# A change to a kernel

A Trainium2 kernel in raw Bass. Each change is traced through the code before it is run; then its result is given, and at the end why.

## The reference

~~~python
import numpy as np
import jax
import jax.numpy as jnp
def _softmax(x, axis=-1):
    return jax.nn.softmax(x, axis=axis)
def _gelu(x):
    return jax.nn.gelu(x, approximate=True)
def _silu(x):
    return jax.nn.silu(x)
def _sigmoid(x):
    return jax.nn.sigmoid(x)
def _layernorm(x, axis=-1, eps=1e-05):
    m = jnp.mean(x, axis=axis, keepdims=True)
    v = jnp.var(x, axis=axis, keepdims=True)
    return (x - m) / jnp.sqrt(v + eps)
def _scatter_add(tgt, idx, src, axis=0):
    return tgt.at[idx].add(src)
def _segment_sum(src, seg, n):
    return jax.ops.segment_sum(src, seg, n)
kernel_name = 'mk_seq_preln_d1_jaxref_r4_f75eec'
def setup_inputs(seed: int=0):
    np.random.seed(seed)
    _w = jnp.asarray
    def _L0_attn_setup():
        import jax, jax.numpy as jnp
        import numpy as np
        D_IN = 256
        D_OUT = 256
        key = jax.random.key(seed)
        kx, kq, kk, kv = jax.random.split(key, 4)
        x = jax.random.normal(kx, (4, 512, D_IN), dtype=jnp.float32)
        s = 1.0 / np.sqrt(D_IN)
        Wq = jax.random.uniform(kq, (D_IN, D_OUT), jnp.float32, -s, s)
        Wk = jax.random.uniform(kk, (D_IN, D_OUT), jnp.float32, -s, s)
        Wv = jax.random.uniform(kv, (D_IN, D_OUT), jnp.float32, -s, s)
        return {'x': x, 'Wq': Wq, 'Wk': Wk, 'Wv': Wv}
    _L0_attn_in = _L0_attn_setup()
    def _L0_ffn_setup():
        import jax, jax.numpy as jnp
        import numpy as np
        B, S, H = (2, 512, 256)
        E_ROUTED = 8
        TOP_K = 2
        I = 512
        key = jax.random.key(seed)
        ks = jax.random.split(key, 9)
        s = 0.02
        return {'x': jax.random.normal(ks[0], (B, S, H), dtype=jnp.float32), 'shared_gate': jax.random.normal(ks[1], (I, H), dtype=jnp.float32) * s, 'shared_up': jax.random.normal(ks[2], (I, H), dtype=jnp.float32) * s, 'shared_down': jax.random.normal(ks[3], (H, I), dtype=jnp.float32) * s, 'gate_w': jax.random.normal(ks[4], (E_ROUTED, H, I), dtype=jnp.float32) * s, 'up_w': jax.random.normal(ks[5], (E_ROUTED, H, I), dtype=jnp.float32) * s, 'down_w': jax.random.normal(ks[6], (E_ROUTED, I, H), dtype=jnp.float32) * s, 'router_w': jax.random.normal(ks[7], (E_ROUTED, H), dtype=jnp.float32) * s, 'routing_bias': jnp.zeros((E_ROUTED,), dtype=jnp.float32)}
    _L0_ffn_in = _L0_ffn_setup()
    _d = {'L0_attn_x': _L0_attn_in['x'], 'L0_attn_Wq': _L0_attn_in['Wq'], 'L0_attn_Wk': _L0_attn_in['Wk'], 'L0_attn_Wv': _L0_attn_in['Wv'], 'L0_ffn_shared_gate': _L0_ffn_in['shared_gate'], 'L0_ffn_shared_up': _L0_ffn_in['shared_up'], 'L0_ffn_shared_down': _L0_ffn_in['shared_down'], 'L0_ffn_gate_w': _L0_ffn_in['gate_w'], 'L0_ffn_up_w': _L0_ffn_in['up_w'], 'L0_ffn_down_w': _L0_ffn_in['down_w'], 'L0_ffn_router_w': _L0_ffn_in['router_w'], 'L0_ffn_routing_bias': _L0_ffn_in['routing_bias']}
    _x0 = _d['L0_attn_x']
    _d['L0_attn_x'] = jax.random.normal(jax.random.fold_in(jax.random.key(seed), 1), (8, 512, 256), dtype=_x0.dtype)
    del _x0
    return _d
def reference(L0_attn_x, L0_attn_Wq, L0_attn_Wk, L0_attn_Wv, L0_ffn_shared_gate, L0_ffn_shared_up, L0_ffn_shared_down, L0_ffn_gate_w, L0_ffn_up_w, L0_ffn_down_w, L0_ffn_router_w, L0_ffn_routing_bias):
    def _L0_attn_ref(x, Wq, Wk, Wv):
        import jax, jax.numpy as jnp
        import numpy as np
        D_IN = 256
        D_OUT = 256
        n = x.shape[1]
        q = jnp.einsum('bnd,de->bne', x, Wq)
        k = jnp.einsum('bnd,de->bne', x, Wk)
        v = jnp.einsum('bnd,de->bne', x, Wv)
        scores = jnp.einsum('bqe,bke->bqk', q, k)
        causal = jnp.tril(jnp.ones((n, n), dtype=bool))
        scores = jnp.where(causal, scores, -jnp.inf)
        attn = jax.nn.softmax(scores / jnp.sqrt(jnp.float32(k.shape[-1])), axis=-1)
        return jnp.einsum('bqk,bke->bqe', attn, v)
    def _L0_ffn_ref(x, shared_gate, shared_up, shared_down, gate_w, up_w, down_w, router_w, routing_bias):
        import jax, jax.numpy as jnp
        import numpy as np
        B, S, H = (2, 512, 256)
        E_ROUTED = 8
        TOP_K = 2
        I = 512
        b, s, h = x.shape
        shared = jnp.einsum('bsi,hi->bsh', jax.nn.silu(jnp.einsum('bsh,ih->bsi', x, shared_gate)) * jnp.einsum('bsh,ih->bsi', x, shared_up), shared_down)
        logits = jnp.einsum('bsh,eh->bse', x, router_w) + routing_bias
        probs = jax.nn.sigmoid(logits)
        scores, indices = jax.lax.top_k(probs, TOP_K)
        scores = scores / jnp.sum(scores, axis=-1, keepdims=True)
        t = b * s
        xf = x.reshape(t, h)
        idx = indices.reshape(t, TOP_K)
        sc = scores.reshape(t, TOP_K)
        w = jnp.zeros((t, E_ROUTED), dtype=x.dtype)
        w = w.at[jnp.arange(t)[:, None], idx].add(sc)
        g = jax.nn.silu(jnp.einsum('th,ehi->tei', xf, gate_w))
        u = jnp.einsum('th,ehi->tei', xf, up_w)
        combined = jnp.einsum('tei,eih,te->th', g * u, down_w, w)
        return shared + combined.reshape(b, s, h)
    x = L0_attn_x
    x = x + _L0_attn_ref(_layernorm(x, axis=-1), L0_attn_Wq, L0_attn_Wk, L0_attn_Wv)
    x = x + _L0_ffn_ref(_layernorm(x, axis=-1), L0_ffn_shared_gate, L0_ffn_shared_up, L0_ffn_shared_down, L0_ffn_gate_w, L0_ffn_up_w, L0_ffn_down_w, L0_ffn_router_w, L0_ffn_routing_bias)
    return x
_drawn_inputs = setup_inputs
def setup_inputs(seed=0):
    import zlib
    import numpy as np
    out = dict(_drawn_inputs(seed))
    spreads = {'L0_ffn_routing_bias': (0.0, 0.8)}
    factors = {'L0_ffn_gate_w': 3.398,
     'L0_ffn_up_w': 3.355,
     'L0_ffn_down_w': 3.355,
     'L0_ffn_router_w': 3.923,
     'L0_ffn_shared_gate': 2.858,
     'L0_ffn_shared_up': 2.692,
     'L0_ffn_shared_down': 2.703}
    for name, (base, spread) in spreads.items():
        noise = np.random.default_rng([zlib.crc32(name.encode()), seed]).standard_normal(out[name].shape)
        drawn = base * np.exp(spread * noise) if base else spread * noise
        out[name] = jnp.asarray(drawn.astype(out[name].dtype))
    for name, factor in factors.items():
        out[name] = (out[name] * factor).astype(out[name].dtype)
    return out
~~~

## The kernel

This version passes the check below. Parts that the changes do not touch are left out, as marked.

~~~python
from contextlib import ExitStack
import concourse.bass as bass
from concourse import mybir
F32 = mybir.dt.float32
F16 = mybir.dt.float16
U8 = mybir.dt.uint8
BF16 = mybir.dt.bfloat16
I32 = mybir.dt.int32
ALU = mybir.AluOpType
ACT = mybir.ActivationFunctionType
X = mybir.AxisListType.X
ds = bass.ds
P = 128
B, S, D = 8, 512, 256
T = B * S
E, TOPK, I = 8, 2, 512
NB = S // P
KD = D // P
KI = I // P
NP = NB * (NB + 1) // 2
TT = 256
HP = P // 2
UNITS = (TOPK * T - E) // HP + E
PAIRS = (TOPK * T // HP - 3 * E) // 4
HALVES = E - 1
# ... lines 26 to 28 left out
SINGLES = (UNITS - 4 * PAIRS - HALVES) // 2
TAB = PAIRS + SINGLES + HALVES
# ... lines 31 to 34 left out
MAT = KD * I
WJ = 3 * MAT
# ... lines 37 to 43 left out
SHARED = T // TT
# ... lines 45 to 47 left out
FIRST_ADDS = (("pair", 0), ("single", 0), ("single", 1), ("pair", 1), ("single", 2), ("single", 3), ("single", 4),
              ("pair", 2))
FIRST_SINGLES, FIRST_HALF = 6, 2
assert UNITS == 4 * PAIRS + 2 * SINGLES + HALVES and PAIRS % 2 == 0
def group_adds(i):
    return (("pair", 2 * i - 1), ("half", i - FIRST_HALF - 1), ("single", i + 3), ("pair", 2 * i))
def added():
    total, after = 0, {}
    for kind, n in [*FIRST_ADDS, *(a for i in range(2, GROUPS) for a in group_adds(i)), ("pair", PAIRS - 1)]:
        if 0 <= n < dict(pair=PAIRS, single=SINGLES, half=HALVES)[kind]:
# ... lines 58 to 71 left out
def wait(eng, sem, value):
    if isinstance(value, int) and value <= 0:
        return
    eng.wait_ge(sem, value)
def gate(eng, sem, value, passed):
# ... lines 77 to 79 left out
    eng.sem_inc(passed, 1)
class Chain:
    def __init__(self, eng, sem, per, run, k=0):
        self.eng, self.sem, self.per, self.run, self.k = eng, sem, per, run, k
# ... lines 84 to 90 left out
def build(nc, x, wq_t, wk_t, wv, w_all, router, bias, out):
    with ExitStack() as ctx:
# ... lines 93 to 95 left out
        def sem(name):
            return ctx.enter_context(nc.semaphore(name))
        rows = nc.dram_tensor("rows", [ROWS, RC], I32, kind="Internal").ap()
        w = sb("w", (E + 1) * 2 * WJ, F16)
        x1 = sb("x1", B * NB * D, F32)
        wm = sb("wm", 2 * KD * D, F16)
        wvs = sb("wvs", 2 * KD * D, F16)
        rw = sb("rw", 2 * KD * E, F16)
# ... lines 104 to 106 left out
        xnrow = sb("xnrow", 2 * NB * D, F16)
        tt = sb("tt", 2 * KD * S, F16)
        v = sb("v", 2 * NB * D, F16)
        xnt = sb("xnt", 2 * KD * S, F16)
        p32 = sb("p32", 2 * S, F32)
        phl = sb("phl", 4 * S, F16)
        ptr = sb("ptr", 2 * NP * P, F16)
        xrow = [sb(f"xrow{k}", NB * RW, F16) for k in range(2)]
        xn2t = sb("xn2t", 2 * KD * S, F16)
        th = sb("th", 2 * 2 * TT, F32)
        h = sb("h", 2 * KI * TT, F16)
        wst = sb("wst", 2 * CH, F32)
        ident = sb("ident", P, BF16)
        maskb = sb("maskb", P, BF16)
        tri = sb("tri", P, F16)
        ones = sb("ones", P, F16)
# ... lines 123 to 147 left out
        mask = sb("mask", NB * E, F16)
        msum = sb("msum", E, F32)
        cum = sb("cum", E, F32)
        cumh = sb("cumh", E, F16)
# ... lines 152 to 163 left out
        h_odd = p32[:, :].bitcast(F16)
# ... lines 165 to 167 left out
        h_s = xnrow
        ht = v
        ysb = (p32, phl[:, :].bitcast(F32))
        aux = wm[:, 0:16 * (1 + E)].bitcast(I32)
        aux_s = wm[:, 16 * (1 + E):24 * (1 + E)].bitcast(I32)
        ysb_s = tt[:, :].bitcast(F32)
        tabs = phl[:, :].bitcast(F32)
        tio, oh, ot = (tabs[:, i * PAIRS * E:(i + 1) * PAIRS * E] for i in range(3))
        tf = tabs[:, 3 * PAIRS * E:3 * PAIRS * E + 16 * E]
        ti = tabs[:, 3 * PAIRS * E + 16 * E:3 * PAIRS * E + 21 * E].bitcast(I32)
        tsum = tabs[:, 3 * PAIRS * E + 21 * E:3 * PAIRS * E + 21 * E + 2 * PAIRS]
# ... lines 179 to 184 stand in the diff
        G, U, Y = [bank[0], bank[2]], [bank[1], bank[3]], bank[4]
        PT0, PT1, PT2 = bank[5], bank[6], bank[7]
        GS, US, YS = bank[6], bank[7], bank[5]
        T_BANK, V_BANK, S_BANK, PV_BANK = (PT0, PT1), (U[0], U[1]), (G[1], PT0, PT1, PT2), (G[0], PT2)
        c_rdy = sem("c_rdy")
        c_dve = sem("c_dve")
        c_pad = sem("c_pad")
        small_in = sem("small_in")
# ... lines 193 to 239 left out
        xs_in = [sem("xs_in0"), sem("xs_in1")]
        ax_in = [sem(f"ax_in{i}") for i in range(4)]
        as_in = [sem(f"as_in{i}") for i in range(4)]
        gs_mm, ds_mm = sem("gs_mm"), sem("ds_mm")
        fs_tanh, fs_h, fs_hi, fs_lo = (sem(f"fs_{n}") for n in ("tanh", "h", "hi", "lo"))
        hs_in = sem("hs_in")
        ys_read = sem("ys_read")
        xh_in = [sem("xh_in0"), sem("xh_in1")]
# ... lines 248 to 253 stand in the diff
        R_STEPS = 13
        LN_STEPS = 6
        T_STEPS, T2_STEPS, T3_STEPS = 20, 28, 26
        ROWS_PER = TOPK * NB * 16
        R_MASK = 7
        AW = 2 * (1 + E)
        def at(q):
            return q * (q + 1) // 2
# ... lines 262 to 292 left out
        LAST_CHUNKS = ((G[1], U[1]), (US, YS))
        def blk(t3):
            return t3.rearrange("p (n d) -> p n d", n=NB)
        def w_ap(j, part, off, n):
            at_ = part * WJ + off
            if isinstance(j, int):
                return w[:, j * (2 * WJ) + at_:j * (2 * WJ) + at_ + n]
            return w[:, :].bitcast(U8)[:, ds(j * (4 * WJ) + 2 * at_, 2 * n)].bitcast(F16)
        PASSES = ((0, 0), (0, 1), (1, 0))
        block = ctx.enter_context(nc.Block())
        @block.sync
        def _(sp):
            def x_load(b):
                if b < B:
                    sp.dma_start(blk(x1[:, b * NB * D:(b + 1) * NB * D]),
                                 x[b * S:(b + 1) * S, :].rearrange("(n p) d -> p n d", p=P)).then_inc(x_in[b], 16)
            def w_load(g):
                if g >= (E + 1) * CHUNKS:
                    return
                wait(sp, w_lo, g - 1)
                sp.dma_start(wst[:, (g % 2) * CH:(g % 2 + 1) * CH],
                             w_all[:, g * CH:(g + 1) * CH]).then_inc(w_in[g % 2], 16)
            def xn_transpose(b):
                if b >= B:
                    return
                if b != 1:
                    wait(sp, s_mm, NB * (1 if b == 2 else b))
# ... lines 320 to 322 left out
            def xn2_transpose(b, h2):
# ... lines 324 to 326 left out
                if h2 == 0:
                    wait(sp, gu_mm, 4 * b - 4)
# ... lines 329 to 333 left out
            def p_transpose(b, q):
                wait(sp, pv_mm, 2 * b)
# ... lines 336 to 340 left out
            def out_base(b):
# ... lines 342 to 344 left out
                sp.dma_start(out[ds(b * S, S), :].rearrange("(n p) d -> p n d", p=P),
                             blk(x1[:, ds(b * (NB * D), NB * D)])).then_inc(out_done, 16)
# ... lines 347 to 433 left out
            def load_pair_rows(row, ring, read):
                slot = ring % 2
                free_rows(read)
                sp.dma_start_transpose(
                    xt[:, slot * 4 * TT:(slot + 1) * 4 * TT].rearrange("p (c r) -> p c r", r=TT),
                    rows[ds(row, TT), 0:D].bitcast(F16)).then_inc(xt_in[slot], 16)
# ... lines 440 to 445 left out
            def load_single_rows(row, slot, read):
                gate(sp, gs_mm, read, sp_past)
                sp.dma_start_transpose(
                    xs_t[:, slot * 4 * P:(slot + 1) * 4 * P].rearrange("p (c r) -> p c r", r=P),
                    rows[ds(row, P), 0:D].bitcast(F16)).then_inc(xs_in[slot], 16)
# ... lines 451 to 457 left out
            def load_half_rows(m):
# ... lines 459 to 461 left out
                sp.dma_start_transpose(
                    xh[:, m % 2 * 4 * P:(m % 2 + 1) * 4 * P].rearrange("p (c r) -> p c r", r=P),
                    rows[ds(half_row(m), P), 0:D].bitcast(F16)).then_inc(xh_in[m % 2], 16)
            def load_half_aux(m):
# ... lines 466 to 469 left out
                sp.dma_start(aux_h[0:HP, m % 2 * (1 + E):(m % 2 + 1) * (1 + E)],
                             rows[ds(half_row(m), HP), D:RC]).then_inc(ah_in[m % 2], 16)
            def hs_transpose(k, slot):
                gate(sp, ds_mm, k - 1, sp_past)
                gate(sp, fs_lo, k + 1, sp_past)
                sp.dma_start_transpose(
                    ht[:, slot * 8 * P:(slot + 1) * 8 * P].rearrange("p (c r) -> p c r", r=P),
                    h_s[:, 0:4 * TT]).then_inc(hs_in, 16)
            def first_groups():
# ... lines 479 to 502 left out
                sp.wait_ge(out_done, 16 * B)
                load_half_rows(0)
            def group(i):
                par = i % 2
                if i + 3 < SINGLES:
                    hs_transpose(i + 3, 1 - par)
                if i + 5 < SINGLES:
                    load_single_rows(single_row(i + 5), 1 - par, i + 4)
                load_pair_rows(pair_row(2 * i + 2), 0, 4 * i + (2 * SHARED + 2))
                load_pair_aux(pair_row(2 * i + 1), 1 + 2 * par, 8 * i - 8 * par, after("pair", 2 * i - 3))
                if i + 4 < SINGLES:
                    load_single_aux(single_row(i + 4), par, 8 * i + (16 - 8 * par), after("single", i + 2))
                load_half_rows(i - 1)
                load_pair_rows(pair_row(2 * i + 3), 1, 4 * i + (2 * SHARED + 4))
                load_pair_aux(pair_row(2 * i + 2), 2 - 2 * par, 8 * i + 8 * par, after("pair", 2 * i - 2))
                load_half_aux(i - 2)
# ... lines 519 to 541 left out
        def _(pool):
# ... lines 543 to 577 left out
            def rstd_of(i, lns, run, rdy, put, per):
# ... lines 579 to 581 left out
                wait(pool, put, run * per)
# ... lines 583 to 603 left out
            def w_low(g):
                j, c = divmod(g, CHUNKS)
                pool.wait_ge(w_hi, g + 1)
                cc.tensor_tensor(w_ap(j, 1, c * CH, CH), wst[:, (g % 2) * CH:(g % 2 + 1) * CH],
                                 w_ap(j, 0, c * CH, CH), ALU.subtract).then_inc(w_lo, 1)
# ... lines 609 to 745 left out
            def group(i):
                y_add(2 * i - 1)
                if 0 <= i - FIRST_HALF - 1 < HALVES:
                    y_add_half(i - FIRST_HALF - 1)
                if i + 3 < SINGLES:
                    y_add_single(i + 3)
                y_add(2 * i)
# ... lines 753 to 769 left out
            pool.wait_ge(out_done, 16 * B)
# ... lines 771 to 778 left out
        def _(act):
            a = nc.scalar
            def copy(o, i, scale=1.0):
                return a.activation(o, i, ACT.Copy, scale=scale)
            def w_scale(g):
                piece = wst[:, (g % 2) * CH:(g % 2 + 1) * CH]
                act.wait_ge(w_in[g % 2], 16 * (g // 2 + 1))
                copy(piece, piece, WS).then_inc(w_scaled, 1)
            def w_high(g):
# ... lines 788 to 794 left out
                copy(w_ap(j, 0, c * CH, CH), wst[:, (g % 2) * CH:(g % 2 + 1) * CH]).then_inc(w_hi, 1)
            def xn_normalise(b):
# ... lines 797 to 801 left out
                wait(act, xn_lo, b - 1)
# ... lines 803 to 806 left out
            def xn_high(b):
# ... lines 808 to 810 left out
                wait(act, xnt_in, 16 * b - 16)
                copy(xnrow[:, :].rearrange("p (n c) -> p n c", n=NB)[:, :, 0:D], blk(xn32[:, :])).then_inc(xn_hi, 1)
            def gate_fn(t):
                return (ACT.Silu, 0.0, 1.0 / WS) if by_silu(t) else (ACT.Tanh, 0.0, 0.5 / WS)
            def tanh(t, half):
# ... lines 816 to 818 left out
                wait(act, f_lo, t * 2 - 2 + half + 1)
                a.activation(th[:, half * 512:(half + 1) * 512], G[half][:, :], *gate_fn(t)).then_inc(f_tanh, 1)
            def split_h(t, half):
# ... lines 822 to 827 left out
                wait(act, dn_mm, t * 2 - (4 if shared else 2) + half + 1)
                copy((h_of_tile(t) if shared else h)[:, half * 512:(half + 1) * 512],
                     th[:, half * 512:(half + 1) * 512]).then_inc(f_hi, 1)
            def ffn_half(t, half):
                tanh(t, half)
                split_h(t, half)
            def t_high(b, m):
# ... lines 835 to 839 left out
                wait(act, s_mm, b * NB)
                copy(tt[:, m * S:(m + 1) * S], T_BANK[m][:, :]).then_inc(t_hi, 1)
            def v_high(b, m):
# ... lines 843 to 845 left out
                wait(act, pv_mm, 2 * b)
                copy(v[:, m * S:(m + 1) * S], V_BANK[m][:, :]).then_inc(v_hi, 1)
            def exp_of(b, q):
                n = (q + 1) * P
                act.wait_ge(s_nm, NB * b + q + 1)
                if q == 0:
                    wait(act, sum_dve, 2 * b)
# ... lines 853 to 855 left out
            def p_high(b, q):
                act.wait_ge(s_exp, NB * b + q + 1)
                wait(act, pt_in[q], 16 * b)
                copy(p_part(q, 0), S_BANK[q][:, 0:(q + 1) * P]).then_inc(p_hi, 1)
# ... lines 860 to 868 left out
            def xn2_normalise(b, h2):
# ... lines 870 to 872 left out
                else:
                    wait(act, xn2_lo, 2 * b)
# ... lines 875 to 890 left out
            def last_xn2_t_high(k):
                act.wait_ge(x7_mm, 2)
                act.wait_ge(s_mm, NB * B)
                copy(xnt4[:, :, k, :], bank3(XN_BANK[k])).then_inc(x7_hi, 1)
            def first_xn_high(k):
                act.wait_ge(xn0_mm, 2)
                copy(xnt4[:, :, k, :], bank3(XN_BANK[k])).then_inc(xn0_hi, 1)
            def wv_high():
                act.wait_ge(wv_in, 16)
                copy(wvs[:, 0:KD * D], tt[:, 0:1024].bitcast(F32), WS).then_inc(wv_hi, 1)
            def router_high():
                act.wait_ge(small_in, 32)
                copy(rw[:, 0:KD * E], tt[:, 1024:1024 + 2 * KD * E].bitcast(F32), WS).then_inc(rw_hi, 1)
            def wm_high():
                act.wait_ge(prep_mm, 1)
                copy(wm[:, 0:KD * D], PT0[:, :], WS).then_inc(wm_hi, 1)
# ... lines 907 to 1116 left out
            def y_copy_single(k, slot, cnt, free):
# ... lines 1118 to 1121 left out
                a.activation(ysb_s[:, slot * D:(slot + 1) * D], YS[:, 0:D], ACT.Copy,
                             scale=score(aux_s[:, :], j, slot * (1 + E))).then_inc(ys_read, 1)
            def single_h(k):
                act.wait_ge(gs_mm, k + 1)
                wait(act, fs_lo, k)
                a.activation(th_s[:, 0:512], GS[:, :], ACT.Silu, scale=1.0 / WS).then_inc(fs_tanh, 1)
                act.wait_ge(fs_h, k + 1)
                wait(act, hs_in, 16 * k)
                copy(h_s[:, 0:512], th_s[:, 0:512]).then_inc(fs_hi, 1)
            def first_groups():
                ffn_half(SHARED, 0)
                ffn_half(SHARED, 1)
                single_h(0)
                ffn_half(SHARED + 1, 0)
# ... lines 1136 to 1141 left out
                ffn_half(SHARED + 1, 1)
                y_copy_single(1, 1, 16, 0)
                ffn_half(SHARED + 2, 0)
# ... lines 1145 to 1147 left out
                ffn_half(SHARED + 2, 1)
                single_h(4)
                ffn_half(SHARED + 3, 0)
# ... lines 1151 to 1154 left out
                ffn_half(SHARED + 3, 1)
                y_copy_single(4, 0, 32, 48)
            def y_copy_half(m):
                slot = m % 2
                j = expert(PAIRS + SINGLES + m)
                gate(act, ah_in[slot], 16 * (m // 2) + 16, act_past)
                gate(act, y_out, after("half", m - 2), act_past)
                gate(act, dh_mm, m + 1, act_past)
                a.activation(yh[0:HP, slot * D:(slot + 1) * D], YS[0:HP, 0:D], ACT.Copy,
                             scale=score(aux_h[0:HP, :], j, slot * (1 + E))).then_inc(yh_read, 1)
            def half_h(m):
                act.wait_ge(gh_mm, m + 1)
                wait(act, fh_lo, m)
                a.activation(th_h, GS[:, 0:TT], ACT.Silu, scale=1.0 / WS).then_inc(fh_tanh, 1)
# ... lines 1169 to 1187 stand in the diff
                    y_copy_single(k, k % 2, 16 * (k // 2), after("single", k - 4 if k < 6 else k - 2))
                if i + 4 < SINGLES:
                    single_h(i + 4)
                ffn_half_and(t + 1, 0, 2 * i)
                y_copy_of(2 * i)
                if i - FIRST_HALF < HALVES:
                    half_h(i - FIRST_HALF)
                ffn_half_and(t + 1, 1, *[PAIRS + SINGLES + i - FIRST_HALF] * (i - FIRST_HALF < HALVES))
            def copy_parts(n, ring, j):
# ... lines 1197 to 1200 left out
            def last_group():
                n = PAIRS - 1
                t = SHARED + n
                ffn_half_and(t - 1, 0, n - 2)
                y_copy_of(n - 2)
                ffn_half_and(t - 1, 1, n - 1)
                ffn_half_and(t, 0, n)
# ... lines 1208 to 1216 left out
                for c in range(2):
                    act.wait_ge(f_h, t * 2 + 2 + c)
                    copy(h[:, 512 + c * TT:512 + (c + 1) * TT], th[:, 512 + c * TT:512 + (c + 1) * TT]).then_inc(f_hi, 1)
# ... lines 1220 to 1223 left out
            for i in range(2, GROUPS - 1):
                group(i)
            last_group()
        @block.vector
        def _(dve):
# ... lines 1229 to 1233 left out
            def low(o, full, hi, scale=None):
                if scale is None:
                    return d.tensor_tensor(o, full, hi, ALU.subtract)
                return d.scalar_tensor_tensor(out=o, in0=full, scalar=scale, in1=hi, op0=ALU.mult, op1=ALU.subtract)
            def x_of(b):
                return lambda i: x1[:, ds(b * (NB * D) + i * D, D)]
# ... lines 1240 to 1243 left out
            def aggregate(b, i, lns, shifted, tile):
                done = b * LN_STEPS
                dve.wait_ge(lns, done + 1)
                wait(dve, shifted, b)
# ... lines 1248 to 1262 left out
            def shift_1(b):
                if b < B:
                    dve.wait_ge(rstd1_rdy, b + 1)
                    wait(dve, xn_put, b)
# ... lines 1267 to 1274 left out
            def shift_2(b):
                dve.wait_ge(rstd2_rdy, b + 1)
                wait(dve, xn2_put, 2 * b)
                shift(1, nmr2, shift2)
            def first_xn_normalise():
                dve.wait_ge(shift1, 1)
                for i in (2, 3):
                    ins = d.tensor_scalar(xn32[:, i * D:(i + 1) * D], x1[:, i * D:(i + 1) * D], rstd[0][:, i:i + 1],
                                          nmr[:, i:i + 1], ALU.mult, ALU.add)
                ins.then_inc(xn0_dve, 1)
            def first_xn_low(k):
                dve.wait_ge(xn0_hi, k + 1)
                low(xnt4[:, :, KD + k, :], bank3(XN_BANK[k]), xnt4[:, :, k, :]).then_inc(xn0_lo, 1)
            def wv_low():
                dve.wait_ge(wv_hi, 1)
                low(wvs[:, KD * D:2 * KD * D], tt[:, 0:1024].bitcast(F32), wvs[:, 0:KD * D], WS).then_inc(wv_lo, 1)
            def router_low():
                dve.wait_ge(rw_hi, 1)
                low(rw[:, KD * E:2 * KD * E], tt[:, 1024:1024 + 2 * KD * E].bitcast(F32), rw[:, 0:KD * E],
                    WS).then_inc(rw_lo, 1)
            def wm_low():
                dve.wait_ge(wm_hi, 1)
                low(wm[:, KD * D:2 * KD * D], PT0[:, :], wm[:, 0:KD * D], WS).then_inc(wm_lo, 1)
# ... lines 1298 to 1375 left out
            def ffn_half(t, half):
                ffn_gate(t, half)
                ffn_up(t, half)
            def ffn_low(t, half):
                if isinstance(t, int) and t < 0:
                    return
                ht_ = h_of_tile(t) if isinstance(t, int) else h
                dve.wait_ge(f_hi, t * 2 + half + 1)
                low(ht_[:, (2 + half) * 512:(3 + half) * 512], th[:, half * 512:(half + 1) * 512],
                    ht_[:, half * 512:(half + 1) * 512]).then_inc(f_lo, 1)
# ... lines 1386 to 1392 left out
            def last_xn2_t_low(k):
                dve.wait_ge(x7_hi, k + 1)
                low(xnt4[:, :, KD + k, :], bank3(XN_BANK[k]), xnt4[:, :, k, :]).then_inc(x7_lo, 1)
            def last_xn2_low(h2):
                dve.wait_ge(xn2_hi, 2 * B - 2 + h2 + 1)
                r0 = xrow[(B - 1) % 2][:, :].rearrange("p (n c) -> p n c", n=NB)[:, 2 * h2:2 * h2 + 2]
                low(r0[:, :, D:2 * D], blk(xn32[:, :])[:, 2 * h2:2 * h2 + 2], r0[:, :, 0:D]).then_inc(xn2_lo, 1)
# ... lines 1400 to 1416 left out
            def minus_max(b, q):
                dve.wait_ge(s_max, NB * b + q + 1)
                if q == 0:
                    wait(dve, s_exp, NB * b)
                d.tensor_scalar(nm[:, q:q + 1], mx[:, q:q + 1], -1.0 / (16.0 * WS), None,
                                ALU.mult).then_inc(s_nm, 1)
            def p_low(b, q):
                dve.wait_ge(p_hi, NB * b + q + 1)
                low(p_part(q, 1), S_BANK[q][:, 0:(q + 1) * P], p_part(q, 0)).then_inc(p_lo, 1)
# ... lines 1426 to 1633 left out
            ffn_low(1, 1)
# ... lines 1635 to 1640 left out
            def iteration(i):
# ... lines 1642 to 1658 left out
                ffn_low(2 * i - 4, 0)
# ... lines 1660 to 1667 left out
                ffn_low(2 * i - 4, 1)
# ... lines 1669 to 1673 left out
                ffn_low(2 * i - 3, 0)
                add_attention(i, 1, 2)
                add_shared(2 * i - 4)
                ffn_low(2 * i - 3, 1)
# ... lines 1678 to 1706 left out
            ffn_low(10, 0)
# ... lines 1708 to 1710 left out
            ffn_low(10, 1)
# ... lines 1712 to 1723 left out
            ffn_low(11, 0)
            aggregate_2(7)
            ffn_low(11, 1)
# ... lines 1727 to 1734 left out
            ffn_low(12, 0)
            last_xn2_low(1)
            ffn_low(12, 1)
# ... lines 1738 to 1744 left out
            ffn_low(13, 0)
# ... lines 1746 to 1752 left out
            ffn_low(13, 1)
# ... lines 1754 to 1757 left out
            ffn_low(14, 0)
            add_shared(13)
            ffn_low(14, 1)
# ... lines 1761 to 1764 left out
            ffn_low(15, 0)
            ffn_low(15, 1)
            add_shared(14)
            table_of_singles()
            def single_h(k):
# ... lines 1770 to 1773 left out
                dve.wait_ge(fs_hi, k + 1)
                low(h_s[:, 512:1024], tb, h_s[:, 0:512]).then_inc(fs_lo, 1)
            def ffn(t, half):
                ffn_half(t, half)
                ffn_low(t, half)
            def half_h(m):
                dve.wait_ge(fh_tanh, m + 1)
                d.scalar_tensor_tensor(out=th_h, in0=th_h, scalar=1.0 / WS, in1=US[:, 0:TT], op0=ALU.mult,
# ... lines 1782 to 1790 stand in the diff
                ffn(t + 1, 0)
                if half:
                    half_h(i - FIRST_HALF)
                ffn(t + 1, 1)
            def last_half():
                t = SHARED + PAIRS - 1
                for c in range(2):
                    tb = th[:, 512 + c * TT:512 + (c + 1) * TT]
# ... lines 1799 to 1801 left out
                for c in range(2):
                    dve.wait_ge(f_hi, t * 2 + 2 + c)
                    low(h[:, 1536 + c * TT:1536 + (c + 1) * TT], th[:, 512 + c * TT:512 + (c + 1) * TT],
                        h[:, 512 + c * TT:512 + (c + 1) * TT]).then_inc(f_lo, 1)
            add_shared(SHARED - 1)
            ffn(SHARED, 0)
            ffn(SHARED, 1)
            single_h(0)
            ffn(SHARED + 1, 0)
            single_h(1)
            single_h(2)
            ffn(SHARED + 1, 1)
            table_of_halves()
            ffn(SHARED + 2, 0)
            table_of_pairs()
            single_h(3)
            ffn(SHARED + 2, 1)
            single_h(4)
# ... lines 1820 to 1830 stand in the diff
            last_half()
        @block.tensor
        def _(pe):
            mm = nc.tensor.matmul
            def wm_product():
                pe.wait_ge(qk_in, 32)
                for m in range(KD):
                    for k in range(KD):
                        ins = mm(PT0[:, m * D:(m + 1) * D],
# ... lines 1840 to 1846 left out
            def gate_up(t, half, j, moving, shape3, covered=False, mats=(0, 1)):
                if not covered:
                    pe.wait_ge(f_h, t * 2 - 2 + half + 1)
                for m in mats:
                    o = (G[half], U[half])[m]
                    for i in range(2):
# ... lines 1853 to 1856 left out
                        for k in range(KD):
                            for ws, ms in PASSES:
                                ins = mm(dst, w_ap(j, ws, m * MAT + k * I + (2 * half + i) * P, P),
# ... lines 1860 to 1863 left out
            def first_transposes(h):
                pe.wait_ge((xn_put, xn0_dve)[h], 1)
                for n in (2 * h, 2 * h + 1):
                    for k in range(KD):
                        ins = mm(XN_BANK[k][:, n * P:(n + 1) * P], xn32[:, n * D + k * P:n * D + (k + 1) * P],
                                 ident32, start=True, stop=True)
                ins.then_inc(xn0_mm, 1)
            def down_half(t, half, j, o):
                hb = h_of_tile(t)
                pe.wait_ge(f_lo, t * 2 + half + 1)
                cnt = half * 3 * KI
                for i in (2 * half, 2 * half + 1):
                    for hs, ws in PASSES:
                        for a in range(2):
                            ins = mm(o[:, a * D:(a + 1) * D],
                                     hb[:, (hs * KI + i) * TT + a * P:(hs * KI + i) * TT + (a + 1) * P],
                                     w_ap(j, ws, 2 * MAT + i * D, D), start=(cnt == 0),
                                     stop=(cnt == 6 * KI - 1), skip_group_check=True)
# ... lines 1882 to 1892 left out
            def last_transposes(h2):
# ... lines 1894 to 1898 left out
                for n in (2 * h2, 2 * h2 + 1):
                    for k in range(KD):
                        ins = mm(XN_BANK[k][:, n * P:(n + 1) * P], xn32[:, n * D + k * P:n * D + (k + 1) * P],
                                 last_ident, start=True, stop=True)
                ins.then_inc(x7_mm, 1)
            def logits(r):
                o = PT0 if r == B - 1 else Y
                xn2_ready(r)
                if r < B - 1:
                    wait(pe, y_read, 2 * r - 2)
# ... lines 1909 to 1912 left out
                for i in range(NB):
                    cnt = 0
                    for k in range(KD):
                        for xs, ws in PASSES:
                            ins = mm(o[:, i * E:(i + 1) * E], xn24(r)[:, i, xs * KD + k, :],
                                     rw[:, (ws * KD + k) * E:(ws * KD + k + 1) * E],
# ... lines 1919 to 1921 left out
            def prefix(r):
# ... lines 1923 to 1926 left out
                mm(o[:, c:c + NB * E], tri[:, :], mask[:, :], start=True, stop=False)
                for i in range(NB - 1):
                    n = NB - 1 - i
                    mm(o[:, c + (i + 1) * E:c + NB * E].rearrange("p (n e) -> p n e", e=E), ones[:, :],
                       mask[:, i * E:(i + 1) * E].unsqueeze(1).to_broadcast([P, n, E]),
                       start=False, stop=False)
                mm(o[:, c:c + NB * E].rearrange("p (n e) -> p n e", e=E), ones[:, :],
                   cumh[:, :].unsqueeze(1).to_broadcast([P, NB, E]), start=False, stop=True).then_inc(px_mm, 1)
            def pv(b, first, last):
                if first == 0:
                    pe.wait_ge(v_lo, 2 * b + 2)
                    wait(pe, f_sg, 4 * (b - 2) + 3)
                    if b:
                        pe.wait_ge(x1_put, NB * (b - 1) + 2)
                for q in range(first, last):
# ... lines 1942 to 1945 left out
                    for kb in range(q + 1):
                        for ps, vs in PASSES:
                            ins = mm(PV_BANK[q // 2][:, (q % 2) * D:(q % 2 + 1) * D],
# ... lines 1949 to 1956 left out
            def t_product(b, first, last):
                if b >= B:
                    return
                wait(pe, xnt_in, b * 16)
# ... lines 1961 to 1963 left out
                for m in range(first, last):
# ... lines 1965 to 1967 left out
                    for k in range(KD):
                        for ws, ms in PASSES:
                            ins = mm(T_BANK[m][:, :].rearrange("p (n r) -> p n r", r=P),
                                     wm[:, (ws * KD + k) * D + m * P:(ws * KD + k) * D + (m + 1) * P],
# ... lines 1972 to 1974 left out
            def v_product(b, first, last):
                if b >= B:
                    return
                wait(pe, xnt_in, b * 16)
# ... lines 1979 to 1981 left out
                for m in range(first, last):
                    wait(pe, f_h, 4 * (b - 3) + 3 + m)
# ... lines 1984 to 1994 left out
            def scores(b, first, last):
                for q in range(first, last):
# ... lines 1997 to 2003 left out
                    elif q == 3:
                        wait(pe, x1_put, NB * b)
# ... lines 2006 to 2015 left out
            def shared_gate_up(t, half):
# ... lines 2017 to 2029 left out
                wait(pe, f_h, t * 2 - 2 + half + 1)
                gate_up(t, half, 0, half_batch(xn24(c), i), True, covered=True)
            def shared_down(t, first, last):
                c, i = divmod(t, 2)
                if first == 0:
# ... lines 2035 to 2038 left out
                    wait(pe, y_read, t)
                for half in range(first, last):
                    down_half(t, half, 0, Y)
            def counts():
                pe.wait_ge(x1_put, NB * B)
                pe.wait_ge(px_dve, 3 * B - 1)
                mm(PT2[:, 0:E], ones[:, :], cumh[:, :], start=True, stop=True).then_inc(cnt_mm, 1)
# ... lines 2046 to 2139 left out
            def single_gate_up(k, slot, cnt, halves_done=None):
                j = expert(k + PAIRS)
                pe.wait_ge(xs_in[slot], cnt)
                wait(pe, fs_h, k)
                if halves_done is not None:
                    pe.wait_ge(fh_h, halves_done)
                for m, o in enumerate((GS, US)):
                    cnt = 0
                    for kk in range(KD):
                        for xs, ws in PASSES:
                            c = slot * 4 + xs * KD + kk
                            ins = mm(o[:, :], xs_t[:, c * P:(c + 1) * P], w_ap(j, ws, m * MAT + kk * I, I),
# ... lines 2152 to 2154 left out
            def single_down(k, slot, halves_read=None):
                j = expert(k + PAIRS)
                pe.wait_ge(hs_in, 16 * k + 16)
                wait(pe, ys_read, k)
                if halves_read is not None:
                    pe.wait_ge(yh_read, halves_read)
                cnt = 0
                for i in range(KI):
                    for hs, ws in PASSES:
                        c = slot * 8 + hs * KI + i
                        ins = mm(YS[:, 0:D], ht[:, c * P:(c + 1) * P], w_ap(j, ws, 2 * MAT + i * D, D),
                                 start=(cnt == 0), stop=(cnt == 3 * KI - 1))
# ... lines 2167 to 2208 left out
            def half_gate_up(m, slot, cnt, singles, chunks):
                j = expert(m + (PAIRS + SINGLES))
                if 0 in chunks:
                    pe.wait_ge(xh_in[slot], cnt)
                    pe.wait_ge(fs_h, singles)
                    wait(pe, fh_h, m)
                for i in chunks:
                    for mat, o in enumerate((GS, US)):
                        cnt = 0
                        for k in range(KD):
                            for ws, ms in PASSES:
                                c = (slot * 4 + ms * KD + k) * P
                                ins = mm(o[:, i * HP:(i + 1) * HP], w_ap(j, ws, mat * MAT + k * I + i * P, P),
                                         xh[:, c:c + HP], start=(cnt == 0), stop=(cnt == 3 * KD - 1))
                                cnt += 1
                if KI - 1 in chunks:
                    ins.then_inc(gh_mm, 1)
            def half_down(m, singles):
# ... lines 2227 to 2248 stand in the diff
                if i + 3 < SINGLES:
                    single_down(i + 3, 1 - par, passed or None)
                if i + 4 < SINGLES:
                    single_gate_up(i + 4, par, 8 * i + (48 - 8 * par), passed or None)
                if passed < HALVES:
                    expert(PAIRS + SINGLES + passed)
                def between(*chunks):
                    if passed < HALVES:
                        half_gate_up(passed, par, 8 * i - 8 * par, min(i + 5, SINGLES), chunks)
                pe.wait_ge(xt_in[1], 16 * i + 16)
                gate_up(t + 1, 0, expert(2 * i + 1), pair_moving(1), False)
                expert(2 * i + 2)
                pe.wait_ge(y_read, t)
                down_half(t, 0, expert(2 * i), Y)
                between(0)
                down_half(t, 1, expert(2 * i), Y)
                between(1)
                gate_up(t + 1, 1, expert(2 * i + 1), pair_moving(1), False, mats=(0,))
                between(2, 3)
                gate_up(t + 1, 1, expert(2 * i + 1), pair_moving(1), False, covered=True, mats=(1,))
            def down_parts(t, j, pieces):
                pe.wait_ge(y_read, t)
                for low, chunks, parts in pieces:
                    pe.wait_ge(f_lo, t * 2 + low)
                    for a in parts:
                        for i in chunks:
                            for k, (hs, ws) in enumerate(PASSES):
                                ins = mm(PARTS[a][:, 0:D],
                                         h[:, (hs * KI + i) * TT + a * P:(hs * KI + i) * TT + (a + 1) * P],
                                         w_ap(j, ws, 2 * MAT + i * D, D), start=(i == 0 and k == 0),
                                         stop=(i == KI - 1 and k == 2))
                        if chunks[-1] == KI - 1:
                            ins.then_inc(dn_mm, 1)
            def last_gate_up(t, j, moving):
                pe.wait_ge(f_h, t * 2)
                pe.wait_ge(ys_read, SINGLES)
                pe.wait_ge(yh_read, HALVES)
                for i, banks in enumerate(LAST_CHUNKS):
                    for m, o in enumerate(banks):
                        cnt = 0
                        for k in range(KD):
                            for ws, ms in PASSES:
                                ins = mm(o[:, 0:TT], w_ap(j, ws, m * MAT + k * I + (2 + i) * P, P),
# ... lines 2292 to 2294 left out
            def last_group():
# ... lines 2296 to 2304 left out
                pe.wait_ge(fs_h, SINGLES)
                pe.wait_ge(fh_h, HALVES)
# ... lines 2307 to 2314 left out
            for i in range(2, GROUPS - 1):
                group(i)
            last_group()
def kernel(**inputs):
# ... lines 2319 to 2325 left out
    def down(a):
        return a.reshape(KI, P, D).transpose(1, 0, 2).reshape(P, KI * D)
# ... lines 2328 to 2344 left out
~~~

## The check

Each version is built for the chip and then run in the instruction-level simulator with its race detector on. The run must end, and the outputs must be finite and agree with the reference within bounds. A version can fail by a data race, a semaphore race, a deadlock, NaN or inf, wrong values, a read of memory that it has not written, or a refusal by the build. The simulator fills memory that was never written with NaN and refuses most reads of bytes that still belong to an earlier tile.

## Change 1, to the kernel above

~~~diff
--- before.py
+++ after.py
@@ -179,6 +179,8 @@
         xh = x1[:, 0:4 * P].bitcast(F16)
         aux_h = x1[:, 4 * P:4 * P + 2 * (1 + E)].bitcast(I32)
         yh = x1[:, 8 * P:8 * P + 2 * D]
+        yt = x1[:, 12 * P:14 * P + P].bitcast(F16)
+        ident16 = x1[:, 16 * P:16 * P + P // 2].bitcast(F16)
         th_h = th_s[:, 512:768]
         h_h = h_s[:, 1024:1536]
         bank = [ctx.enter_context(nc.psum_tensor(f"bank{i}", [P, 512], F32)) for i in range(8)]
@@ -248,6 +250,7 @@
         ah_in = [sem("ah_in0"), sem("ah_in1")]
         gh_mm, dh_mm, yh_read = sem("gh_mm"), sem("dh_mm"), sem("yh_read")
         fh_tanh, fh_h, fh_hi, fh_lo = (sem(f"fh_{n}") for n in ("tanh", "h", "hi", "lo"))
+        yt_mm, yt_hi, yt_lo, id16_rdy = (sem(n) for n in ("yt_mm", "yt_hi", "yt_lo", "id16_rdy"))
         y_out = sem("y_out")
         out_done = sem("out_done")
         sp_past, pool_past, dve_past, act_past = (sem(f"{n}_past") for n in ("sp", "pool", "dve", "act"))
@@ -1169,19 +1172,25 @@
                 act.wait_ge(fh_h, m + 1)
                 wait(act, dh_mm, m)
                 copy(h_h[:, 0:TT], th_h).then_inc(fh_hi, 1)
-            def ffn_half_and(t, half, *entries):
+            def yt_high(m):
+                act.wait_ge(yt_mm, m + 1)
+                wait(act, dh_mm, m)
+                copy(yt[:, 0:P], YS[:, D:D + P]).then_inc(yt_hi, 1)
+            def ffn_half_and(t, half, *entries, back=None):
                 tanh(t, half)
                 for n in entries:
                     expert(n)
+                if back is not None:
+                    yt_high(back)
                 split_h(t, half)
             def y_copy_of(n):
                 y_copy(n, n % 4, 16 * (n // 4) + 16, after("pair", n - 4))
             def group(i):
-                t = 2 * i + SHARED
-                ffn_half_and(t, 0, 2 * i - 1)
+                t, m = 2 * i + SHARED, i - FIRST_HALF - 1
+                ffn_half_and(t, 0, 2 * i - 1, back=m if 0 <= m < HALVES else None)
                 y_copy_of(2 * i - 1)
-                if 0 <= i - FIRST_HALF - 1 < HALVES:
-                    y_copy_half(i - FIRST_HALF - 1)
+                if 0 <= m < HALVES:
+                    y_copy_half(m)
                 ffn_half_and(t, 1, *[PAIRS + i + 3] * (i + 3 < SINGLES))
                 if i + 3 < SINGLES:
                     k = i + 3
@@ -1782,9 +1791,15 @@
                                        op1=ALU.mult).then_inc(fh_h, 1)
                 dve.wait_ge(fh_hi, m + 1)
                 low(h_h[:, TT:2 * TT], th_h, h_h[:, 0:TT]).then_inc(fh_lo, 1)
-            def group(i, single=True, half=True):
+            def yt_low(m):
+                dve.wait_ge(yt_hi, m + 1)
+                low(yt[:, P:2 * P], YS[:, D:D + P], yt[:, 0:P]).then_inc(yt_lo, 1)
+            def group(i, single=True, half=True, back=True):
                 t = 2 * i + SHARED
-                ffn(t, 0)
+                ffn_half(t, 0)
+                if back:
+                    yt_low(i - FIRST_HALF - 1)
+                ffn_low(t, 0)
                 ffn(t, 1)
                 if single:
                     single_h(i + 4)
@@ -1820,11 +1835,14 @@
             ffn(SHARED + 3, 0)
             single_h(5)
             ffn(SHARED + 3, 1)
-            with dve.Fori(2, SINGLES - 4) as i:
+            dve.wait_ge(out_done, 16 * B)
+            d.tensor_copy(ident16, ident[:, :]).then_inc(id16_rdy, 1)
+            group(FIRST_HALF, back=False)
+            with dve.Fori(FIRST_HALF + 1, SINGLES - 4) as i:
                 group(i)
             group(SINGLES - 4, single=False)
             for i in range(SINGLES - 3, GROUPS - 1):
-                group(i, single=False, half=False)
+                group(i, single=False, half=False, back=i - FIRST_HALF - 1 < HALVES)
             ffn(SHARED + PAIRS - 2, 0)
             ffn(SHARED + PAIRS - 2, 1)
             ffn(SHARED + PAIRS - 1, 0)
@@ -2227,22 +2245,38 @@
                 j = expert(m + (PAIRS + SINGLES))
                 pe.wait_ge(fh_lo, m + 1)
                 pe.wait_ge(ys_read, singles)
+                wait(pe, yt_lo, m)
+                for a in range(2):
+                    cnt = 0
+                    for i in range(KI):
+                        for ws, hs in PASSES:
+                            ins = mm(YS[:, D + a * HP:D + (a + 1) * HP],
+                                     w_ap(j, ws, 2 * MAT + i * D + a * P, P),
+                                     h_h[:, (hs * KI + i) * HP:(hs * KI + i + 1) * HP], start=(cnt == 0),
+                                     stop=(cnt == 3 * KI - 1))
+                            cnt += 1
+                ins.then_inc(yt_mm, 1)
+            def half_back(m):
+                if m == 0:
+                    pe.wait_ge(id16_rdy, 1)
+                pe.wait_ge(yt_lo, m + 1)
                 wait(pe, yh_read, m)
-                cnt = 0
-                for i in range(KI):
-                    for hs, ws in PASSES:
-                        ins = mm(YS[:, 0:D], h_s[:, 1024 + (hs * KI + i) * HP:1024 + (hs * KI + i) * HP + P],
-                                 w_ap(j, ws, 2 * MAT + i * D, D), start=(cnt == 0), stop=(cnt == 3 * KI - 1))
-                        cnt += 1
+                for a in range(2):
+                    for part in range(2):
+                        c = part * P + a * HP
+                        ins = mm(YS[:, a * P:(a + 1) * P], yt[:, c:c + P], ident16, start=(part == 0),
+                                 stop=(part == 1))
                 ins.then_inc(dh_mm, 1)
             def group(i):
                 t, par, passed = 2 * i + SHARED, i % 2, i - FIRST_HALF
                 pe.wait_ge(xt_in[0], 16 * i + 16)
                 gate_up(t, 0, expert(2 * i), pair_moving(0), False)
                 expert(2 * i + 1)
+                if 0 < passed <= HALVES:
+                    half_down(passed - 1, min(i + 3, SINGLES))
                 down(t - 1, expert(2 * i - 1))
                 if 0 < passed <= HALVES:
-                    half_down(passed - 1, min(i + 3, SINGLES))
+                    half_back(passed - 1)
                 gate_up(t, 1, expert(2 * i), pair_moving(0), False)
                 if i + 4 < SINGLES:
                     expert(PAIRS + i + 4)
~~~

### Trace

1. Hunks in order.
- Aliases: `yt` is x1 fp32 columns 1536:1920, viewed as 768 f16. `ident16` is columns 2048:2112, viewed as 128 f16.
- Four new semaphores: `yt_mm`, `yt_hi`, `yt_lo`, `id16_rdy`.
- ACT: `yt_high` reads `YS[:, D:D+P]` into `yt[:, 0:P]`, between `tanh` and `split_h` of the group's first half.
- DVE: `yt_low` writes `yt[:, P:2P]`; `ident16` is copied after `out_done`; group 2 is peeled off the loop.
- PE: `half_down` now makes a transposed product in YS columns 256:384, and `half_back` transposes it back into YS columns 0:256.

2. Constants. UNITS = 8184//64 + 8 = 135, PAIRS = (128-24)//4 = 26, HALVES = 7, SINGLES = (135-104-7)//2 = 12. `FIRST_HALF` = 2.

3. Do the three engines make the same number of trips?
- PE runs the pair of functions for `0 < passed <= HALVES`, so i = 3..9 and m = 0..6.
- ACT uses `0 <= m < HALVES` with m = i-3, the same trips.
- DVE: group 2 has `back=False`, Fori(3, 8) gives m = 0..4, group 8 gives m = 5, and group 9 has 6 < 7. Group 10 has 7 < 7, false.
- Seven each, so the counts agree.

4. Shapes of the first product. The stationary operand is `w_ap(..., P)` [128,128], the moving operand is `h_h` [128,64], and the output is [128 d, 64 tokens] at YS 256+64a. The last moving slice is (1*4+3)*64 = 448 to 512, inside `h_h`. Each group has 3*KI = 12 matmuls, and `cnt` restarts for each a. The Trainium skill's PSUM page says `first_mm` clears bits over the whole bank; a=0 is complete before a=1 starts, so no partial sum is lost.

5. Arithmetic of the second product. `yt[:, 0:128]` holds the high parts for (a, token) and 128:256 the low parts. `c = part*P + a*HP` selects 64 good tokens, and high plus low are summed through the identity into `YS[:, a*P:(a+1)*P]`. Token rows 0..63 carry the right numbers, and `y_copy_half` reads `YS[0:HP, 0:D]`.

6. Does a waiting cycle form, m = 0 at i = 3?
- PE: gate_up(t,0), then `half_down(0)`, which waits `fh_lo` 1 (group 2's `half_h(0)`) and `ys_read` 6. ACT's group 2 ends its singles with `y_copy_single(5)`, which gives 6.
- ACT `yt_high(0)` follows `tanh(t,0)`, which needs only the first gate_up. DVE `yt_low` follows `ffn_half(t,0)`.
- `split_h` waits for `dn_mm` of down(t-1), which PE issues before `half_back` and without `yt_lo`. `half_back(0)` then has `yt_lo` 1.
- No cycle. Later trips shift every value by one.

7. Is YS overwritten while it is read? PE's next YS write after `half_down(m)` is `half_back(m)`, which waits `yt_lo` m+1, itself after `yt_hi`. The DVE read follows the ACT read through `dve.wait_ge(yt_hi, m + 1)`.
`half_down(m)` no longer has `wait(pe, yh_read, m)`. Can it meet ACT's `y_copy_half(m-1)` in bank 5? It waits `fh_lo` m+1, which follows `fh_hi` m+1, and ACT issues that copy in group i-1 after `y_copy_half(m-1)`. The skill gives ACT a strict FIFO. For i-1 = 3..8, `single_down` also waited `yh_read`. Ordered.

8. Reuse of `yt` and `h_h`. ACT rewrites `yt` after `wait(act, dh_mm, m)`, and `dh_mm` m is on `half_back(m-1)`'s last matmul. `half_h(m)` rewrites `h_h` after the same count, which lies later than `half_down(m-1)`. Both close.

9. x1 overlaps. `yh` is columns 1024:1536 and `yt` starts at 1536, so they only touch. The x1 store is read until `out_done` 16*B. DVE waits for it directly, and ACT reaches it through `xh_in`, `gh_mm`, `fh_lo` and `yt_mm`, since SP issues `load_half_rows(0)` after that wait. PE gets `ident16` through `id16_rdy`.

10. Operand legality. `low(yt.., YS, yt..)` has one PSUM input. The bf16-to-f16 copy is SBUF to SBUF. Both matmul operands are f16. The order in which PE calls `expert` changed; its body is left out, so nothing is concluded there.

11. Who writes each byte of the stationary slice `yt[:, c:c + P]`?
- part 0, a=0: 0:128. part 0, a=1: 64:192. part 1, a=0: 128:256. All written.
- part 1, a=1: c = 192, slice 192:320. Columns 256:320 have no writer under the name `yt`: `yt_high` ends at P and `yt_low` at 2P.
- Those 64 f16 are x1 fp32 columns 1664:1696, inside batch 1. They hold finished x1 values, so the bytes were written, but as fp32.

12. What do these bytes mean as f16? The upper half of an fp32 near 1 has top exponent bits 01111 or 10000, a finite f16. The lower half is sixteen low mantissa bits, close to uniform, and an f16 exponent of all ones has chance 1/32. There are 32 columns times 128 partitions = 4096 lower halves, so roughly 128 are NaN or inf. The seed makes some certain for practical purposes. The replaced code also read past its data, at `h_s` 1472:1600, but that is f16 storage filled with f16 values.

13. Where do they go? Slice columns 64..127 become output partitions 64..127 of `YS[:, 128:256]`. NaN times an identity zero is NaN and inf times zero is NaN, so the affected rows fill completely. Partitions 0..63 are untouched. ACT reads only 0:HP, and `single_down` later overwrites with `start=(cnt == 0)`. The outputs therefore stay finite. The matmul itself, however, reads and writes non-finite values, at the first `half_back` in group 3.

14. Weighing. Counts, order, banks and arithmetic all close. The remaining fault is the tail of the last stationary slice: fp32 leftovers read as f16, giving NaN in PSUM on the way on every schedule. It breaks the check if non-finite values are caught at the instruction; if only outputs are tested, the rows are discarded and the version would pass. The forecast is NaN on the way, with real doubt on that point.

Verdict before the run: it produces NaN or inf (chance of passing: 41 in 100).

### Result

The version produced NaN or inf.

~~~text
NonfiniteError: x1 has 124 nan elements, 0.7568359375%
~~~

## Trying a fix

Steps 11 and 12 found it: `yt` is an alias of `x1`, and 124 NaN at 0.7568359375% make 16384 elements, the 128 by 128 slice `yt[:, c:c + P]`, here with `c` = 192. Only `HP` columns of each slice are tokens, so the operand can end there.

~~~diff
--- before.py
+++ after.py
@@ -2265,5 +2265,5 @@
                     for part in range(2):
                         c = part * P + a * HP
-                        ins = mm(YS[:, a * P:(a + 1) * P], yt[:, c:c + P], ident16, start=(part == 0),
+                        ins = mm(YS[0:HP, a * P:(a + 1) * P], yt[:, c:c + HP], ident16, start=(part == 0),
                                  stop=(part == 1))
                 ins.then_inc(dh_mm, 1)
~~~

With `HP` columns the four slices cover exactly `yt[:, 0:2 * P]`, all written by `yt_high` and `yt_low`, and the output is `YS[0:HP]`, all that `y_copy_half` reads. Rows 64 to 127 keep older data until `single_down` or the last group starts afresh. Waits and counts are unchanged. What remains is a fault that the early stop hid: a later trip, the changed order of `expert` calls, or a race over `x1`. Chance of passing: 83 in 100.

The patched version passed the check.

The run confirms that the narrower slice ends the non-finite read and that the other changed lines then pass together; a chip run was not made. The patch cures the fault and adds no order. That the last group starts `YS` afresh rests on lines left out. "Only `HP` columns of each slice are tokens" is inexact: at `c` = 0 all 128 are, 64 of them for `a` = 1.

## Why change 1 failed

The deciding rule, that a non-finite operand fails whether or not its products are kept, is read from the message, which names `x1` and not an output, together with the code. From the code, NaN would reach only rows that no printed line reads before they are written again, so on this point only the checker objects. Before the change the equally wide slice of `h_s` passed because its tail held finite f16 values. A chip run was not made.

The trace in hindsight. The forecast was right. Step 11 decided it by asking who writes each byte of the widened slice; step 12 supplied the estimate, which the report bears out.

The result settles the doubt left in steps 13 and 14: the check stops at a non-finite operand, even though the affected rows are discarded. The chance of 41 hedged on that point. Step 10 left the changed `expert` order open because its body is left out. The patched version keeps that order and passes, so the simulator accepts it. No second fault showed.

Two statements were too wide. Step 6 says that `tanh(t, 0)` needs only the first `gate_up`; its line `wait(act, f_lo, t * 2 - 2 + half + 1)` also needs the low part of the previous tile's first half. DVE makes that in the group before, so there is still no cycle. Step 13 lets `single_down` overwrite the rows, which holds only up to group 8; after `half_back(6)` in group 9 they wait for the last group.

To carry over. When an operand's slice is wider than its valid data, compute where it ends and find who wrote the tail and in which dtype. Leftover fp32 bytes viewed as f16 can be NaN and fail this check even if the resulting rows are never read.
